# A change to a kernel

A Trainium2 kernel in raw Bass. Each change is traced through the code before it is run; then its result is given, and at the end why.

## The inputs

The reference program's inputs, by name, type and shape:

~~~text
x: float32 [32, 256, 512]
ctx_512: float32 [32, 256, 256]
L0_xattn_Wq: float32 [512, 512]
L0_xattn_bq: float32 [512]
L0_xattn_Wk: float32 [256, 512]
L0_xattn_bk: float32 [512]
L0_xattn_Wv: float32 [256, 512]
L0_xattn_bv: float32 [512]
L0_xattn_gamma: float32 [512]
L0_xattn_beta: float32 [512]
L1_xattn_Wq: float32 [512, 512]
L1_xattn_bq: float32 [512]
L1_xattn_Wk: float32 [256, 512]
L1_xattn_bk: float32 [512]
L1_xattn_Wv: float32 [256, 512]
L1_xattn_bv: float32 [512]
L1_xattn_Wo: float32 [512, 512]
L1_xattn_bo: float32 [512]
~~~

## The kernel

This version passes the check below. Parts that the changes do not touch are left out, as marked.

~~~python
from contextlib import ExitStack
import concourse.bass as bass
from concourse import mybir
F32 = mybir.dt.float32
F32R = mybir.dt.float32r
ALU = mybir.AluOpType
ACT = mybir.ActivationFunctionType
AX_X = mybir.AxisListType.X
P = 128
BANKS = 8
LOWEST = -3.4028235e38
EPS = 1e-6
FRONT = {"xT", "cT", "rb", "y", "s0", "rs", "wc", "pr"}
# ... lines 14 to 31 stand in the diff
    bank.update(zip(PREP0 + PREP1A + PREP1B + PREP1C, PREP_BANKS))
    return bank
BANK = place_banks()
def front_only(order):
    return [t for t in order if t[0] in FRONT]
def insert_after(order, tile, extra):
    at = order.index(tile) + 1
    return order[:at] + extra + order[at:]
# ... lines 40 to 52 stand in the diff
        n = 16 * (self.known // 2 + 1)
        return n if self.j is None else self.j * 16 + n
    def fill(self, tile):
        b = BANK[tile]
        def upto(order, end):
# ... lines 58 to 66 stand in the diff
    M, C = ctx.shape[1:]
    PAIRS = S // 2
    KD, KC = D // P, C // P
    J = 2 * T // P
    RT, RM = T // P, M // P
    SCALE = float(D) ** -0.5
    assert (T, M, D, C) == (256, 256, 512, 256) and wq0.shape == (D, D)
    x_rows = x.rearrange("s t d -> (s t) d")
    ctx_rows = ctx.rearrange("s m c -> (s m) c")
    out_rows = out.rearrange("s t d -> (s t) d")
    with ExitStack() as whole:
        def sb(name, shape, dt=F32, scope=whole):
            return scope.enter_context(nc.sbuf_tensor(name, shape, dt))
        def pair(name, shape, scope=whole):
            return sb(name + "_hi", shape, F32R, scope), sb(name + "_lo", shape, F32R, scope)
        def sem(name):
            return whole.enter_context(nc.semaphore(name))
        psum = [whole.enter_context(nc.psum_tensor(f"bank{b}", [P, 512], F32)) for b in range(BANKS)]
        ident = sb("ident", [P, P])
        ones_r = sb("ones_r", [P, P], F32R)
        WQK = [pair("wqk0", [P, KD, C]), pair("wqk1", [P, KD, C])]
        WV0 = pair("wv0", [P, KC, D])
        WVO = pair("wvo", [P, KC, D])
# ... lines 90 to 92 left out
        bv0_b = sb("bv0_b", [P, D])
        gamma_b = sb("gamma_b", [P, D])
        beta_b = sb("beta_b", [P, D])
        gamma_col, bv1_col = sb("gamma_col", [P, KD]), sb("bv1_col", [P, KD])
        gscale = sb("gscale", [P, KD])
        XN = [sb("x_even", [P, J, D]), sb("x_odd", [P, J, D])]
        ctxn = sb("ctxn", [P, J, C])
        XT = pair("xT", [P, KD, J * P])
        Y = pair("y", [P, KC, J * P])
        E0 = sb("e0", [P, 2, RM, T])
        N = sb("n", [P, J, D])
# ... lines 104 to 113 stand in the diff
        mv = sb("mv", [P, J, 2])
        var_eps = sb("var_eps", [P, J])
        rstd = sb("rstd", [P, J])
        waited = sb("waited", [P, 2])
        minus_half = sb("minus_half", [P, J])
        CT_even, CN_even = pair("cT_even", [P, KC, J * P]), pair("cn_even", [P, J, C])
        with ExitStack() as stage0:
            wq0_sb = sb("wq0_sb", [P, KD, D], scope=stage0)
            wk0_sb = sb("wk0_sb", [P, KC, D], scope=stage0)
            wv0_sb = sb("wv0_sb", [P, KC, D], scope=stage0)
            wqT0 = sb("wqT0", [P, KD, D], scope=stage0)
            wkT0 = sb("wkT0", [P, KD, C], scope=stage0)
        CT_odd, CN_odd = pair("cT_odd", [P, KC, J * P]), pair("cn_odd", [P, J, C])
        W = pair("w", [P, 2, RM, T])
        WC = pair("wc", [P, 2, KC, T])
        CT, CN = [CT_even, CT_odd], [CN_even, CN_odd]
        with ExitStack() as stage1:
            wq1_sb = sb("wq1_sb", [P, KD, D], scope=stage1)
# ... lines 132 to 136 left out
            wo1_sb = sb("wo1_sb", [P, KD, D], scope=stage1)
# ... lines 138 to 140 left out
            bq1_b = sb("bq1_b", [P, D], scope=stage1)
            bk1_b = sb("bk1_b", [P, D], scope=stage1)
# ... lines 143 to 145 left out
        Y1 = pair("y1", [P, KC, J * P])
        PT = pair("pt", [P, 2, RM, T])
        PC = pair("pc", [P, 2, KC, T])
        E1 = sb("e1", [P, 2, RT, M])
        R = sb("r", [P, J, D])
        filled = [sem(f"filled{b}") for b in range(BANKS)]
# ... lines 152 to 157 stand in the diff
        loaded = {n: sem(f"{n}_loaded") for n in
                  ("wk0", "wv0", "rows0", "rows1", "cols", "wq1", "wk1", "wv1", "wo1")}
# ... lines 160 to 169 stand in the diff
        stats_ready, mv_ready = sem("stats_ready"), sem("mv_ready")
        var_ready, rstd_ready, n_ready = sem("var_ready"), sem("rstd_ready"), sem("n_ready")
        prod_ready, r1_ready = sem("prod_ready"), sem("r1_ready")
        mx1_ready, top1_ready, neg1_ready, rinv1_ready = (sem("mx1_ready"), sem("top1_ready"),
                                                          sem("neg1_ready"), sem("rinv1_ready"))
        scaled_ready, resid_ready = sem("scaled_ready"), sem("resid_ready")
        block = whole.enter_context(nc.Block())
        def at(tile):
            return psum[BANK[tile]]
        def wait_filled(eng, it, name, k=0):
# ... lines 180 to 185 stand in the diff
                iteration(Iteration(PAIRS, 1, j))
                iteration(Iteration(PAIRS, 2, j))
            iteration(Iteration(PAIRS, PAIRS - 1))
            iteration(Iteration(PAIRS, PAIRS))
        @block.sync
        def _(sp):
            def known_early(it, value):
                if it.j is not None:
                    sp.compute_val(value)
                return value
            def rows_of(t, start):
                return t[bass.ds(start, J * P), :].rearrange("(j p) d -> p j d", p=P)
            def by_partition(v):
                return v.rearrange("(k p) -> p k", p=P)
            for k in range(KD):
                sp.dma_start(wq0_sb[:, k, :], wq0[k * P:(k + 1) * P, :]).then_inc(wq0_loaded[k], 16)
            sp.dma_start(wk0_sb[:], wk0.rearrange("(k p) e -> p k e", p=P)).then_inc(loaded["wk0"], 16)
            for t, v in ((bq0_b, bq0), (bk0_b, bk0)):
                sp.dma_start(t[:], v.partition_broadcast(P)).then_inc(loaded["rows0"], 16)
            sp.dma_start(XN[0][:], rows_of(x_rows, 0)).then_inc(x_loaded[0], 16)
            sp.dma_start(ctxn[:], rows_of(ctx_rows, 0)).then_inc(ctx_loaded, 16)
            sp.dma_start(wv0_sb[:], wv0.rearrange("(k p) e -> p k e", p=P)).then_inc(loaded["wv0"], 16)
            for t, v in ((bv0_b, bv0), (gamma_b, gamma), (beta_b, beta), (bo1_b, bo1)):
                sp.dma_start(t[:], v.partition_broadcast(P)).then_inc(rows_in_or_stored, 16)
            sp.dma_start(wq1_sb[:], wq1.rearrange("(k p) e -> p k e", p=P)).then_inc(loaded["wq1"], 16)
            for t, v in ((bq1_b, bq1), (bk1_b, bk1)):
                sp.dma_start(t[:], v.partition_broadcast(P)).then_inc(loaded["rows1"], 16)
            with nc.allow_non_contiguous_dma("two vectors, one element per partition"):
                for t, v in ((gamma_col, gamma), (bv1_col, bv1)):
                    sp.dma_start(t[:], by_partition(v)).then_inc(loaded["cols"], 16)
            sp.dma_start(wk1_sb[:], wk1.rearrange("(k p) e -> p k e", p=P)).then_inc(loaded["wk1"], 16)
            sp.dma_start(wv1_sb[:], wv1.rearrange("(k p) e -> p k e", p=P)).then_inc(loaded["wv1"], 16)
            sp.dma_start(wo1_sb[:], wo1.rearrange("(k p) e -> p k e", p=P)).then_inc(loaded["wo1"], 16)
            def iteration(it):
                more = it.j is not None or it.known < PAIRS - 1
                if more:
# ... lines 222 to 228 stand in the diff
                if more:
                    if it.back:
                        sp.wait_ge(n_ready, n_made)
                    sp.dma_start(XN[1 - it.parity][:], rows_of(x_rows, upcoming))\
                        .then_inc(x_loaded[1 - it.parity], 16)
# ... lines 234 to 245 stand in the diff
                n = it.fill((name, k))
                if it.j is not None or n > 1:
                    pe.wait_ge(emptied[BANK[name, k]], n - 1)
                return at((name, k))
            def end(mm, name, k=0):
                mm.then_inc(filled[BANK[name, k]], 1)
            def passes(w, m):
                return ((w[0], m[0]), (w[0], m[1]), (w[1], m[0]))
            def product(dst, terms, last=True, first=True):
                for n, (w, m) in enumerate(terms):
                    mm = pe.matmul(dst, w, m, start=first and n == 0, stop=last and n == len(terms) - 1)
                return mm
            def transposes(it, name, k, blocks):
                dst = begin(it, name, k)
# ... lines 260 to 262 left out
            def weight_products(it, L, wqT, wkT):
                for k in range(KD):
                    g, h = divmod(k, 2)
                    if h == 0:
                        dst = begin(it, f"wqk{L}", g)
                    for e in range(KD):
# ... lines 269 to 271 left out
                        mm = pe.matmul(dst[:, h * C:(h + 1) * C], wqT[:, e, k * P:(k + 1) * P], wkT[:, e, :],
                                       start=e == 0, stop=e == KD - 1)
                    if h == 1:
                        end(mm, f"wqk{L}", g)
            def spread(it, name, columns):
                transposes(it, name, 0, [columns[:, k:k + 1].to_broadcast([P, P]) for k in range(KD)])
            def transpose_kv(it, name, w, arrived):
                pe.wait_ge(arrived, 16)
                for g in range(2):
# ... lines 281 to 287 stand in the diff
                for k in range(KD):
                    pe.wait_ge(wq0_loaded[k], 16)
                    for e in range(KD):
                        mm = pe.transpose(at(("wqT0", e))[:, k * P:(k + 1) * P], wq0_sb[:, k, e * P:(e + 1) * P],
                                          ident[:])
                        if k == KD - 1:
                            end(mm, "wqT0", e)
                transpose_kv(it, "wkT0", wk0_sb, loaded["wk0"])
                weight_products(it, 0, wqT0, wkT0)
                pe.wait_ge(u_ready, 1)
                spread(it, "u0", terms[0])
            def prepare1a(it):
                pe.wait_ge(loaded["wq1"], 16)
                for e in range(KD):
                    transposes(it, "wqT1", e, [wq1_sb[:, k, e * P:(e + 1) * P] for k in range(KD)])
                transpose_kv(it, "wkT1", wk1_sb, loaded["wk1"])
            def prepare1b(it):
                transpose_kv(it, "wvT1", wv1_sb, loaded["wv1"])
                weight_products(it, 1, wqT1, wkT1)
                pe.wait_ge(dots_ready, (KD + KC + 1) + KD)
                spread(it, "q1", betaq)
# ... lines 309 to 325 stand in the diff
                for k in range(KD):
                    transposes(it, "xT", k, [xn[:, j, k * P:(k + 1) * P] for j in range(J)])
                pe.wait_ge(ctx_loaded, it.times(16, 16))
                for c in range(KC):
                    transposes(it, "cT", c, [ctxn[:, j, c * P:(c + 1) * P] for j in range(J)])
            def transpose_n(it):
                pe.wait_ge(n_ready, it.times(J, 0))
                for k in range(KD):
                    transposes(it, "nT", k, [N[:, j, k * P:(k + 1) * P] for j in range(J)])
            def project(it, name, source, wqk, src):
                dst = [begin(it, name, c) for c in range(KC)]
                for k in range(KD):
                    wait_emptied(pe, it, source, k)
                    for c in range(KC):
                        w = [h[:, k, c * P:(c + 1) * P] for h in wqk]
                        mm = product(dst[c][:], passes(w, [h[:, k, :] for h in src]),
                                     first=k == 0, last=k == KD - 1)
                        if k == KD - 1:
                            end(mm, name, c)
            def spread_r0(it):
                pe.wait_ge(r0s_ready, it.times(1, 1))
                spread(it, "rb", r0s)
            def scores0(it):
# ... lines 349 to 353 left out
                for b in range(2):
                    dst = begin(it, "s0", b)
# ... lines 356 to 364 left out
            def scores1(it):
                ct = CT[1 - it.parity]
                for c in range(KC):
                    wait_emptied(pe, it, "y1", c)
                for b in range(2):
                    dst = begin(it, "s1", b)
                    for tt in range(RT):
# ... lines 372 to 376 left out
                        mm = product(dst[:, tt * M:(tt + 1) * M], terms)
                    end(mm, "s1", b)
            def weigh(it, name, b, cn, probs):
                dst = begin(it, name, b)
                for ct in range(KC):
                    terms = []
                    for mt in range(RM):
                        terms += passes([h[:, b * RM + mt, ct * P:(ct + 1) * P] for h in cn],
                                        [h[:, b, mt, :] for h in probs])
# ... lines 386 to 405 stand in the diff
                    terms += passes([h[:, b, ct, tt * P:(tt + 1) * P] for h in left], [h[:, ct, :] for h in right])
                end(product(dst[:], terms), name, j)
            def iteration(it):
                begin_it = it.j is None and it.known == 0
                if begin_it:
                    prepare0(it)
                if it.front:
# ... lines 413 to 416 left out
                if it.back:
                    transpose_n(it)
                if it.front:
                    spread_r0(it)
                    scores0(it)
                if begin_it:
# ... lines 423 to 453 stand in the diff
        @block.scalar
        def _(act):
            def round_bank(it, name, k, dst, bias=None, scale=None):
                wait_filled(act, it, name, k)
                if bias is not None:
                    i = act.activation(dst, at((name, k))[:], ACT.Identity, bias=bias)
                elif scale is not None:
                    i = act.activation(dst, at((name, k))[:], ACT.Copy, scale=scale)
                else:
                    i = act.activation(dst, at((name, k))[:], ACT.Copy)
                i.then_inc(hi[name] if name in hi else prep_hi, 1)
            def prep_copy(it, name, k, dst, scale=1.0):
                wait_filled(act, it, name, k)
                src = at((name, k))[:, 0:dst.free_size()] if len(dst.shape) == 2 else at((name, k))[:]
                act.activation(dst, src, ACT.Copy, scale=scale).then_inc(emptied[BANK[name, k]], 1)
            def two(t, g):
                return t[:, 2 * g:2 * g + 2, :].rearrange("p k c -> p (k c)")
            def round_weights(it, L, k, scale):
                g, h = divmod(k, 2)
                wait_filled(act, it, f"wqk{L}", g)
                act.activation(WQK[L][0][:, k, :], at((f"wqk{L}", g))[:, h * C:(h + 1) * C], ACT.Copy,
                               scale=scale).then_inc(prep_hi, 1)
# ... lines 476 to 493 left out
            def cut_v0(it):
                act.wait_ge(loaded["wv0"], 16)
                act.activation(WV0[0][:], wv0_sb[:], ACT.Copy).then_inc(wv0_hi, 1)
            def prepare1c(it):
                prep_copy(it, "u1", 0, u_b[1][:])
                for c in range(KC):
                    round_bank(it, "wvo", c, WVO[0][:, c, :])
            def softmax0(it):
                for b in range(2):
                    act.wait_ge(neg0_ready, it.times(2, b + 1))
                    for mt in range(RM):
                        q = b * RM + mt
                        e = act.activation(E0[:, b, mt, :], E0[:, b, mt, :], ACT.Exp,
                                           bias=neg0[:, q:q + 1], accum_out=sum0[:, q:q + 1])
                    e.then_inc(exp0_ready, 1)
                for b in range(2):
                    act.wait_ge(rinv0_ready, it.times(2, b + 1))
                    for mt in range(RM):
                        q = b * RM + mt
                        act.activation(W[0][:, b, mt, :], E0[:, b, mt, :], ACT.Copy,
                                       scale=rinv0[:, q:q + 1]).then_inc(hi["w"], 1)
            def softmax1(it):
                for b in range(2):
                    act.wait_ge(neg1_ready, it.times(2, b - 1))
                    for tt in range(RT):
                        q = b * RT + tt
                        e = act.activation(E1[:, b, tt, :], at(("s1", b))[:, tt * M:(tt + 1) * M], ACT.Exp,
                                           bias=neg1[:, q:q + 1], accum_out=sum1[:, q:q + 1])
# ... lines 522 to 528 stand in the diff
                    act.activation(prod[j % 2][:], prod[j % 2][:], ACT.Copy,
                                   accum_out=r1[:, j:j + 1]).then_inc(r1_ready, 1)
            def halves(t, b):
                return t[:, b].rearrange("p k t -> p (k t)")
            def iteration(it):
                begin_it = it.j is None and it.known == 0
                if begin_it:
                    prepare0(it)
                if it.front:
# ... lines 538 to 541 left out
                    act.wait_ge(ctx_loaded, it.times(16, 16))
                    act.activation(CN[it.parity][0][:], ctxn[:], ACT.Copy).then_inc(hi["cn"], 1)
# ... lines 544 to 564 left out
                if it.front:
                    if begin_it:
                        act.wait_ge(rows_in_or_stored, 16 * ROWS)
# ... lines 568 to 583 left out
        def _(dve):
            rounded = {"prep": 0, "dots": 0}
            def low(it, name, k, dst, high, bias=None, scale=None, per=0, back=0):
                dve.wait_ge(hi[name], it.times(per, k + 1 - back * per))
# ... lines 588 to 592 left out
                i.then_inc(emptied[BANK[name, k]], 1)
            def low_weights(it, name, k, parts, bank_parts, scales):
                rounded["prep"] += len(parts)
                dve.wait_ge(prep_hi, rounded["prep"])
                for (high, lo), src, scale in zip(parts, bank_parts, scales):
                    i = dve.scalar_tensor_tensor(lo, src, scale, high.bitcast(F32), ALU.mult, ALU.subtract)
                i.then_inc(emptied[BANK[name, k]], 1)
            def low_wqk(it, L, scale_of):
                for g in range(KD // 2):
                    bank = at((f"wqk{L}", g))
# ... lines 603 to 617 left out
            def wk_bq(L, wk, bq, bk):
# ... lines 619 to 622 left out
                dve.tensor_scalar(ccol[L], dots[L][:, KD:], SCALE, None, ALU.mult).then_inc(c_ready, 1)
            def prepare0(it):
                for e in (1, 3):
                    wait_filled(dve, it, "wqT0", e)
                    dve.tensor_copy(wqT0[:, e, :], at(("wqT0", e))[:]).then_inc(emptied[BANK["wqT0", e]], 1)
                wait_filled(dve, it, "wkT0", 1)
                dve.tensor_copy(wkT0[:, 2:4, :].rearrange("p k c -> p (k c)"), at(("wkT0", 1))[:])\
                   .then_inc(emptied[BANK["wkT0", 1]], 1)
                dve.wait_ge(loaded["rows0"], 16 * 2)
                dve.wait_ge(loaded["wk0"], 16)
# ... lines 633 to 637 left out
                dve.tensor_scalar(terms[0][:, :KD], dots[0][:, :KD], SCALE, None, ALU.mult).then_inc(u_ready, 1)
                low_wqk(it, 0, lambda k: SCALE)
            def prepare1a(it):
                dve.wait_ge(loaded["cols"], 16 * 2)
                dve.tensor_scalar(gscale[:], gamma_col[:], SCALE, None, ALU.mult).then_inc(gscale_ready, 1)
            def cut_v0(it):
                dve.wait_ge(wv0_hi, 1)
                dve.tensor_tensor(WV0[1][:], wv0_sb[:], WV0[0][:].bitcast(F32), ALU.subtract).then_inc(wv0_ready, 1)
            def row_terms1(it):
                dve.wait_ge(loaded["wq1"], 16)
                dve.wait_ge(loaded["rows1"], 16 * 2)
# ... lines 649 to 651 left out
                dve.tensor_tensor(terms[1][:, :KD], dots[1][:, :KD], gscale[:], ALU.mult).then_inc(u_ready, 1)
            def beta_wq1(it):
                dve.wait_ge(rows_in_or_stored, 16 * ROWS)
                for e in range(KD):
                    wait_emptied(dve, it, "wqT1", e)
                    dot(betaq[:, e:e + 1], wqT1[:, e, :], beta_b[:])
                dots_done()
            def prepare1b(it):
                low_wqk(it, 1, lambda k: gscale[:, k:k + 1])
                wait_filled(dve, it, "q1")
                dve.tensor_tensor(bq1_b[:], at(("q1", 0))[:], bq1_b[:], ALU.add).then_inc(emptied[BANK["q1", 0]], 1)
            def column_terms1(it):
# ... lines 664 to 678 stand in the diff
                    wait_emptied(dve, it, "u0")
                for j in range(J):
                    if it.j is not None or it.known or j:
                        dve.wait_ge(r0_ready, it.times(J, j))
                    dve.tensor_tensor_reduce(RB[:], XN[it.parity][:, j, :], u_b[0][:], 1.0, 0.0, ALU.mult,
                                             ALU.add, r0[:, j:j + 1]).then_inc(r0_ready, 1)
                dve.wait_ge(r0_ready, it.times(J, J))
                dve.tensor_scalar(r0s[:], r0[:], ccol[0][:, KC:KC + 1], None, ALU.add).then_inc(r0s_ready, 1)
            def maxima0(it):
                for b in range(2):
                    if b == 0:
                        wait_emptied(dve, it, "rb")
                    wait_filled(dve, it, "s0", b)
                    dve.memset(waited[:, b:b + 1], 0.0)
                    for mt in range(RM):
# ... lines 694 to 697 left out
                        i.then_inc(*((emptied[BANK["s0", b]], 1) if mt == RM - 1 else (mx0_ready, 1)))
                    dve.wait_ge(mx0_ready, it.times(2, b + 1))
                    wait_emptied(dve, it, "s0", b)
                    q = slice(b * RM, (b + 1) * RM)
                    dve.tensor_scalar(neg0[:, q], mx0[:, q], -1.0, None, ALU.mult).then_inc(neg0_ready, 1)
            def maxima1(it):
                s = ccol[1][:, KC:KC + 1]
                dve.wait_ge(r1_ready, it.times(J, 0))
                for b in range(2):
                    wait_filled(dve, it, "s1", b)
                    q = slice(b * RT, (b + 1) * RT)
                    dve.tensor_reduce(mx1[:, q], at(("s1", b))[:].rearrange("p (t m) -> p t m", t=RT), AX_X,
                                      ALU.max).then_inc(mx1_ready, 1)
                    dve.wait_ge(mx1_ready, it.times(2, b - 1))
                    dve.scalar_tensor_tensor(top1[:, q], r1[:, q], s, mx1[:, q], ALU.add, ALU.add)\
                       .then_inc(top1_ready, 1)
                    dve.wait_ge(top1_ready, it.times(2, b - 1))
                    dve.scalar_tensor_tensor(neg1[:, q], r1[:, q], s, top1[:, q], ALU.add, ALU.subtract)\
                       .then_inc(neg1_ready, 1)
            def normalise0(it):
                for b in range(2):
                    dve.wait_ge(exp0_ready, it.times(2, b + 1))
                    q = slice(b * RM, (b + 1) * RM)
                    dve.reciprocal(rinv0[:, q], sum0[:, q]).then_inc(rinv0_ready, 1)
                for b in range(2):
                    for mt in range(RM):
                        q = b * RM + mt
                        dve.wait_ge(hi["w"], it.times(2 * RM, q + 1))
# ... lines 726 to 731 stand in the diff
                    wait_filled(dve, it, "pr", j)
                    dve.wait_ge(x_biased, it.times(J, j + 1))
                    dve.tensor_tensor(xn[:, j, :], at(("pr", j))[:], xn[:, j, :], ALU.add)\
                       .then_inc(emptied[BANK["pr", j]], 1)
                def statistics(j):
                    wait_emptied(dve, it, "pr", j)
                    dve.bn_stats(stats[:, j, :], xn[:, j, :]).then_inc(stats_ready, 1)
                def aggregate(b):
                    for j in range(b * RT, (b + 1) * RT):
                        dve.bn_aggr(mv[:, j, :], stats[:, j, :]).then_inc(mv_ready, 1)
                    dve.wait_ge(mv_ready, it.times(J, (b + 1) * RT))
                    q = slice(b * RT, (b + 1) * RT)
                    dve.tensor_scalar(var_eps[:, q], mv[:, q, 1], EPS, None, ALU.add).then_inc(var_ready, 1)
                def normalise(j):
# ... lines 746 to 756 stand in the diff
                    low(it, "pt", b, halves(PT[1], b), halves(PT[0], b), per=2, back=1)
                if it.front:
                    add(0)
                    statistics(0)
                    add(1)
                if it.back:
                    cut_pt(0)
                    cut_pt(1)
                if it.front:
# ... lines 766 to 771 stand in the diff
                    add(2)
                    aggregate(0)
                    statistics(2)
                if it.back:
                    cut_pc(0)
                if it.front:
                    if it.back:
                        wait_filled(dve, it, "nT", KD - 1)
                        dve.wait_ge(scaled_ready, it.times(J, 0))
                    normalise(0)
# ... lines 782 to 805 stand in the diff
                begin_it = it.j is None and it.known == 0
                if begin_it:
                    prepare0(it)
                if it.front:
                    for k in range(KD):
                        low(it, "xT", k, XT[1][:, k, :], XT[0][:, k, :], per=KD)
                    for c in range(KC):
                        low(it, "cT", c, CT[it.parity][1][:, c, :], CT[it.parity][0][:, c, :], per=KC)
# ... lines 814 to 831 left out
                if it.back:
                    for c in range(KC):
                        low(it, "y1", c, Y1[1][:, c, :], Y1[0][:, c, :], bias=ccol[1][:, c:c + 1], per=KC, back=1)
                if it.front:
                    wait_filled(dve, it, "rs")
                    for j in range(J):
                        q = slice(j * P, (j + 1) * P)
                        i = dve.tensor_tensor_reduce(halves(E0, 0)[:, q], at(("rs", 0))[:, q], ident[:], 1.0, 0.0, ALU.mult,
                                                     ALU.add, rs[:, j:j + 1])
                    i.then_inc(emptied[BANK["rs", 0]], 1)
                    for b in range(2):
# ... lines 843 to 848 stand in the diff
                if begin_it:
                    prepare1c(it)
            run(dve, iteration)
        @block.gpsimd
        def _(pool):
            pool.memset(ones_r[:].bitcast(F32), 1.0).then_inc(consts_ready, 1)
# ... lines 855 to 857 left out
                               pattern=[[-1, P]], channel_multiplier=1).then_inc(ident_ready, 1)
            pool.memset(minus_half[:], -0.5).then_inc(consts_ready, 1)
            pool.wait_ge(consts_ready, 2)
            def cut_ctx(it):
# ... lines 862 to 867 stand in the diff
                    q = slice(b * RT, (b + 1) * RT)
                    pool.tensor_tensor(rstd[:, q], var_eps[:, q], minus_half[:, q], ALU.pow).then_inc(rstd_ready, 1)
            def row_products(it, blocks):
                for j in blocks:
                    pool.wait_ge(n_ready, it.times(J, j + 1 - J))
# ... lines 873 to 891 stand in the diff
                if it.back:
                    row_products(it, (0, 1))
                    if it.front:
                        scale_n(it)
# ... lines 896 to 902 stand in the diff
                    add_beta(it, (2, 3))
                if it.front:
                    rstds(it)
            def guarded(it):
                if it.j is None and it.known == 0:
                    iteration(it)
                    wait_emptied(pool, it, "u1")
                    pool.wait_ge(beta_ready, 1)
# ... lines 911 to 931 left out
~~~

## The check

Each version is built for the chip and then run in the instruction-level simulator with its race detector on. The run must end, and the outputs must be finite and agree with the reference within bounds. A version can fail by a data race, a semaphore race, a deadlock, NaN or inf, wrong values, a read of memory that it has not written, or a refusal by the build. The simulator fills memory that was never written with NaN and refuses most reads of bytes that still belong to an earlier tile.

## Change 1, to the kernel above

~~~diff
--- before.py
+++ after.py
@@ -14,18 +14,18 @@
 def tiles(name, n):
     return [(name, k) for k in range(n)]
 STEADY = (tiles("xT", 4) + tiles("cT", 2) + tiles("y", 2) + tiles("nT", 4) + tiles("rb", 1) + tiles("s0", 2)
-          + tiles("y1", 2) + tiles("rs", 1) + tiles("wc", 2) + tiles("s1", 2) + tiles("pr", 2) + tiles("pt", 2)
+          + tiles("y1", 2) + [("wc", 0), ("rs", 0), ("wc", 1)] + tiles("s1", 2) + tiles("pr", 2) + tiles("pt", 2)
           + [("pr", 2), ("pc", 0), ("pr", 3), ("pc", 1)] + tiles("out", 4))
 PREP0 = tiles("wqT0", 4) + tiles("wkT0", 2) + tiles("wqk0", 2) + tiles("u0", 1)
 PREP1A = tiles("wqT1", 4) + tiles("wkT1", 2)
 PREP1B = tiles("wvT1", 2) + tiles("wqk1", 2) + tiles("q1", 1)
-PREP1C = tiles("u1", 1) + tiles("wvo", 2) + tiles("bo1", 1)
-PREP_BANKS = (7, 0, 1, 2, 3, 4, 5, 6, 7) + (0, 1, 2, 3, 4, 5) + (6, 7, 2, 3, 4) + (3, 6, 7, 4)
+PREP1C = tiles("u1", 1) + tiles("bo1", 1) + tiles("wvo", 2)
+PREP_BANKS = (7, 0, 1, 2, 3, 4, 5, 6, 7) + (0, 1, 2, 3, 4, 5) + (6, 7, 2, 3, 4) + (3, 4, 6, 7)
 def place_banks():
     bank, turn = {}, 0
     for t in STEADY:
         if t[0] in ("rb", "rs"):
-            bank[t] = (turn + (3 if t[0] == "rb" else 5)) % BANKS
+            bank[t] = (turn + (3 if t[0] == "rb" else 4)) % BANKS
         else:
             bank[t] = turn % BANKS
             turn += 1
@@ -40,13 +40,17 @@
 FIRST = insert_after(insert_after(insert_after(front_only(STEADY), ("y", 1), PREP1A), ("s0", 1), PREP1B),
                      ("pr", 3), PREP1C)
 FIRST = PREP0 + FIRST
-LAST = [t for t in STEADY if t[0] not in FRONT]
+LATE = ("late", 3)
+BANK[LATE] = 0
+BEFORE_LAST = [t for t in STEADY if t != ("out", 3)]
+LAST = insert_after([t for t in STEADY if t[0] not in FRONT], ("y1", 1), [LATE])
 class Iteration:
     def __init__(self, pairs, known, j=None):
         self.pairs, self.known, self.j = pairs, known, j
         self.front = j is not None or known < pairs
         self.back = j is not None or known > 0
         self.parity = known % 2
+        self.before_last, self.last = j is None and known == pairs - 1, j is None and known == pairs
     def times(self, per, plus):
         return self.known * per + plus if self.j is None else self.j * (2 * per) + (self.known * per + plus)
     def loads(self):
@@ -58,9 +62,11 @@
             return sum(1 for t in order[:end] if BANK[t] == b)
         if self.j is None and self.known == 0:
             return upto(FIRST, FIRST.index(tile) + 1)
-        order = LAST if self.j is None and self.known == self.pairs else STEADY
-        steady = upto(STEADY, len(STEADY))
-        return self.times(steady, upto(FIRST, len(FIRST)) - steady + upto(order, order.index(tile) + 1))
+        first, steady = upto(FIRST, len(FIRST)), upto(STEADY, len(STEADY))
+        if self.last:
+            before = first + (self.known - 2) * steady + upto(BEFORE_LAST, len(BEFORE_LAST))
+            return before + upto(LAST, LAST.index(tile) + 1)
+        return self.times(steady, first - steady + upto(STEADY, STEADY.index(tile) + 1))
 def two_cross_attentions(nc, x, ctx, wq0, bq0, wk0, bk0, wv0, bv0, gamma, beta,
                          wq1, bq1, wk1, bk1, wv1, bv1, wo1, bo1, out):
     S, T, D = x.shape
@@ -104,10 +110,11 @@
         rs = sb("rs", [P, J])
         prod = [sb("prod0", [P, D]), sb("prod1", [P, D])]
         bias2 = sb("bias2", [P, D])
+        w_lo_sum = Y[1][:, 0, :]
         r0 = sb("r0", [P, J])
         r0s = sb("r0s", [P, J])
         RB = sb("rb", [P, J * P])
-        bias = [prod[0], prod[1], bias2, RB]
+        bias = [prod[0][:], prod[1][:], bias2[:], RB[:]]
         mx0, neg0, sum0, rinv0 = (sb(n, [P, J]) for n in ("mx0", "neg0", "sum0", "rinv0"))
         r1, mx1, top1, neg1, sum1, rinv1 = (sb(n, [P, J]) for n in ("r1", "mx1", "top1", "neg1", "sum1", "rinv1"))
         stats = sb("stats", [P, J, 6])
@@ -152,6 +159,7 @@
         emptied = [sem(f"emptied{b}") for b in range(BANKS)]
         x_loaded = [sem("x_even_loaded"), sem("x_odd_loaded")]
         ctx_loaded = sem("ctx_loaded")
+        last_stored = sem("last_stored")
         ROWS = 4
         rows_in_or_stored = sem("rows_in_or_stored")
         wq0_loaded = [sem(f"wq0_block{k}_loaded") for k in range(KD)]
@@ -160,10 +168,10 @@
         ident_ready, consts_ready, zeroed = sem("ident_ready"), sem("consts_ready"), sem("zeroed")
         wv0_hi, wv0_ready, gscale_ready = sem("wv0_rounded"), sem("wv0_ready"), sem("gscale_ready")
         dots_ready, u_ready, c_ready = sem("dots_ready"), sem("u_ready"), sem("c_ready")
-        beta_ready = sem("beta_ready")
+        bvwo_ready, beta_ready = sem("bvwo_ready"), sem("beta_ready")
         prep_hi = sem("prep_hi")
         hi = {n: sem(f"{n}_hi_ready") for n in ("xT", "cT", "cn", "y", "w", "wc", "nT", "y1", "pt", "pc")}
-        cn_lo, w_lo = sem("cn_lo_ready"), sem("w_lo_ready")
+        cn_lo, w_lo, w_lo_added = sem("cn_lo_ready"), sem("w_lo_ready"), sem("w_lo_added")
         r0_ready, r0s_ready, exp0_ready = sem("r0_ready"), sem("r0s_ready"), sem("exp0_ready")
         mx0_ready, neg0_ready, rinv0_ready = sem("mx0_ready"), sem("neg0_ready"), sem("rinv0_ready")
         bias_ready, x_biased = sem("bias_ready"), sem("x_biased")
@@ -180,6 +188,9 @@
             eng.wait_ge(filled[BANK[name, k]], it.fill((name, k)))
         def wait_emptied(eng, it, name, k=0):
             eng.wait_ge(emptied[BANK[name, k]], it.fill((name, k)))
+        before_last = Iteration(PAIRS, PAIRS - 1)
+        def residual_of(it):
+            return XN[1 - before_last.parity] if it.last else R
         def run(eng, iteration):
             iteration(Iteration(PAIRS, 0))
             with eng.Fori(0, (PAIRS - 2) // 2) as j:
@@ -222,7 +233,7 @@
                     upcoming = known_early(it, it.times(J * P, J * P))
                     cT_filled = known_early(it, it.fill(("cT", KC - 1)))
                     cn_cut = known_early(it, it.times(1, 1))
-                if it.back:
+                if it.back and not it.last:
                     finished = known_early(it, it.times(J * P, -J * P))
                     n_made = known_early(it, it.times(J, 0))
                     out_made = [known_early(it, it.fill(("out", j))) for j in range(J)]
@@ -234,12 +245,22 @@
                     sp.wait_ge(filled[BANK["cT", KC - 1]], cT_filled)
                     sp.wait_ge(cn_lo, cn_cut)
                     sp.dma_start(ctxn[:], rows_of(ctx_rows, upcoming)).then_inc(ctx_loaded, 16)
-                if it.back:
+                if it.back and not it.before_last and not it.last:
                     for j in range(J):
                         sp.wait_ge(emptied[BANK["out", j]], out_made[j])
                     sp.dma_start(rows_of(out_rows, finished), R[:]).then_inc(rows_in_or_stored, 16)
+                if it.last:
+                    for j in range(J - 1):
+                        wait_emptied(sp, before_last, "out", j)
+                    wait_emptied(sp, it, *LATE)
+                    sp.dma_start(rows_of(out_rows, (PAIRS - 2) * J * P), R[:]).then_inc(rows_in_or_stored, 16)
+                    for j in range(J):
+                        wait_emptied(sp, it, "out", j)
+                        start = ((PAIRS - 1) * J + j) * P
+                        sp.dma_start(out_rows[start:start + P, :], residual_of(it)[:, j, :]).then_inc(last_stored, 16)
             run(sp, iteration)
-            sp.wait_ge(rows_in_or_stored, 16 * (ROWS + PAIRS))
+            sp.wait_ge(rows_in_or_stored, 16 * (ROWS + PAIRS - 1))
+            sp.wait_ge(last_stored, 16 * J)
         @block.tensor
         def _(pe):
             def begin(it, name, k=0):
@@ -281,7 +302,7 @@
                     transposes(it, name, g, [w[:, c, e * P:(e + 1) * P]
                                              for e in (2 * g, 2 * g + 1) for c in range(KC)])
             def warm_up():
-                for _ in range(8):
+                for _ in range(5):
                     pe.matmul(psum[0][:], ones_r[:], ones_r[:, 0:1].to_broadcast([P, 512]), start=True, stop=True)
             def prepare0(it):
                 pe.wait_ge(ident_ready, 2)
@@ -309,17 +330,16 @@
             def prepare1c(it):
                 pe.wait_ge(u_ready, 2)
                 spread(it, "u1", terms[1])
+                pe.wait_ge(bvwo_ready, 3)
+                dst = begin(it, "bo1")
+                end(product(dst[:], [(ones_r[:].bitcast(F32), wq1_sb[:, 0, :])]), "bo1")
                 for g in range(2):
                     wait_emptied(pe, it, "wvT1", g)
                 pe.wait_ge(loaded["wo1"], 16)
-                pe.wait_ge(loaded["cols"], 16 * 2)
                 for c in range(KC):
                     dst = begin(it, "wvo", c)
                     end(product(dst[:, :D], [(wvT1[:, h, c * P:(c + 1) * P], wo1_sb[:, h, :])
                                              for h in range(KD)]), "wvo", c)
-                dst = begin(it, "bo1")
-                end(product(dst[:, :D], [(bv1_col[:, h:h + 1].to_broadcast([P, P]), wo1_sb[:, h, :])
-                                         for h in range(KD)]), "bo1")
             def transpose_inputs(it):
                 xn = XN[it.parity]
                 pe.wait_ge(x_loaded[it.parity], it.loads())
@@ -386,20 +406,22 @@
                     mm = product(dst[:, ct * T:(ct + 1) * T], terms)
                 end(mm, name, b)
             def weigh0(it, b):
+                pe.wait_ge(w_lo, it.times(2 * RM, (b + 1) * RM))
                 if b == 0:
                     pe.wait_ge(cn_lo, it.times(1, 1))
                 weigh(it, "wc", b, CN[it.parity], W)
             def row_sums(it):
-                pe.wait_ge(w_lo, it.times(2 * RM, 2 * RM))
+                pe.wait_ge(w_lo_added, it.times(1, 1))
                 dst = begin(it, "rs")
-                end(product(dst[:], [(ones_r[:], h[:, :, mt, :]) for mt in range(RM) for h in W]), "rs")
+                end(product(dst[:], [(ones_r[:], W[0][:, :, mt, :]) for mt in range(RM)] + [(ones_r[:], w_lo_sum)]),
+                    "rs")
             def transpose_probs(it, b):
                 wait_emptied(pe, it, "s1", b)
                 transposes(it, "pt", b, [E1[:, b, tt, mt * P:(mt + 1) * P] for mt in range(RM) for tt in range(RT)])
-            def apply(it, name, source, j, left, right):
+            def apply(it, name, j, source, left, right):
                 b, tt = divmod(j, RT)
                 if tt == 0:
-                    wait_emptied(pe, it, source, b)
+                    wait_emptied(pe, before_last if name == "late" else it, source, b)
                 dst = begin(it, name, j)
                 terms = []
                 for ct in range(KC):
@@ -423,31 +445,33 @@
                     prepare1b(it)
                 if it.back:
                     project(it, "y1", "nT", WQK[1], NT)
-                if it.front:
+                if it.last:
+                    apply(it, *LATE, "pc", PC, WVO)
+                if it.front:
+                    weigh0(it, 0)
                     row_sums(it)
-                    weigh0(it, 0)
                     weigh0(it, 1)
                 if it.back:
                     scores1(it)
                 if it.front:
                     if begin_it:
                         pe.wait_ge(wv0_ready, 1)
-                    apply(it, "pr", "wc", 0, WC, WV0)
-                    apply(it, "pr", "wc", 1, WC, WV0)
+                    apply(it, "pr", 0, "wc", WC, WV0)
+                    apply(it, "pr", 1, "wc", WC, WV0)
                 if it.back:
                     transpose_probs(it, 0)
                     transpose_probs(it, 1)
                 for b in range(2):
                     if it.front:
-                        apply(it, "pr", "wc", 2 + b, WC, WV0)
+                        apply(it, "pr", 2 + b, "wc", WC, WV0)
                     if it.back:
                         wait_emptied(pe, it, "pt", b)
                         weigh(it, "pc", b, CN[1 - it.parity], PT)
                 if begin_it:
                     prepare1c(it)
                 if it.back:
-                    for j in range(J):
-                        apply(it, "out", "pc", j, PC, WVO)
+                    for j in range(J - 1 if it.before_last else J):
+                        apply(it, "out", j, "pc", PC, WVO)
             pe.wait_ge(consts_ready, 1)
             warm_up()
             run(pe, iteration)
@@ -522,7 +546,7 @@
                     e.then_inc(emptied[BANK["s1", b]], 1)
             def bias_of_rows(it, j):
                 wait_emptied(act, it, "rs")
-                act.activation(bias[j][:], bv0_b[:], ACT.Copy, scale=rs[:, j:j + 1]).then_inc(bias_ready, 1)
+                act.activation(bias[j], bv0_b[:], ACT.Copy, scale=rs[:, j:j + 1]).then_inc(bias_ready, 1)
             def row_terms(it, blocks):
                 for j in blocks:
                     act.wait_ge(prod_ready, it.times(J, j + 1 - J))
@@ -664,15 +688,16 @@
                 wait_emptied(dve, it, "q1")
                 dve.wait_ge(loaded["wk1"], 16)
                 wk_bq(1, wk1_sb, bq1_b, bk1_b)
-            def prepare1c(it):
-                for c in range(KC):
-                    low_weights(it, "wvo", c, [[h[:, c, :] for h in WVO]], [at(("wvo", c))[:]], [1.0])
+            def finish_beta(it):
                 wait_filled(dve, it, "bo1")
                 dve.wait_ge(rows_in_or_stored, 16 * ROWS)
                 dve.tensor_tensor(bo1_b[:], at(("bo1", 0))[:, 0:D], bo1_b[:], ALU.add)\
                    .then_inc(emptied[BANK["bo1", 0]], 1)
                 wait_emptied(dve, it, "bo1")
                 dve.tensor_tensor(beta_b[:], beta_b[:], bo1_b[:], ALU.add).then_inc(beta_ready, 1)
+            def prepare1c(it):
+                for c in range(KC):
+                    low_weights(it, "wvo", c, [[h[:, c, :] for h in WVO]], [at(("wvo", c))[:]], [1.0])
             def row_terms0(it):
                 dve.wait_ge(x_loaded[it.parity], it.loads())
                 if it.j is None and it.known == 0:
@@ -726,6 +751,12 @@
                         dve.scalar_tensor_tensor(W[1][:, b, mt, :], E0[:, b, mt, :], rinv0[:, q:q + 1],
                                                  W[0][:, b, mt, :].bitcast(F32), ALU.mult, ALU.subtract)\
                            .then_inc(w_lo, 1)
+            def output(it, j, name="out", pair_of=None):
+                wait_filled(dve, it, name, j)
+                dve.wait_ge(resid_ready, (pair_of or it).times(J, j + 1 - J))
+                r = residual_of(pair_of or it)
+                dve.scalar_tensor_tensor(r[:, j, :], at((name, j))[:], rinv1[:, j:j + 1], r[:, j, :],
+                                         ALU.mult, ALU.add).then_inc(emptied[BANK[name, j]], 1)
             def norm_and_output(it):
                 xn = XN[it.parity]
                 def add(j):
@@ -746,11 +777,6 @@
                     dve.wait_ge(rstd_ready, it.times(2, j // RT + 1))
                     dve.tensor_scalar(N[:, j, :], xn[:, j, :], mv[:, j, 0:1], rstd[:, j:j + 1], ALU.subtract,
                                       ALU.mult).then_inc(n_ready, 1)
-                def output(j):
-                    wait_filled(dve, it, "out", j)
-                    dve.wait_ge(resid_ready, it.times(J, j + 1 - J))
-                    dve.scalar_tensor_tensor(R[:, j, :], at(("out", j))[:], rinv1[:, j:j + 1], R[:, j, :],
-                                             ALU.mult, ALU.add).then_inc(emptied[BANK["out", j]], 1)
                 def cut_pc(b):
                     low(it, "pc", b, halves(PC[1], b), halves(PC[0], b), per=2, back=1)
                 def cut_pt(b):
@@ -766,6 +792,8 @@
                     statistics(1)
                 if it.back:
                     wait_emptied(dve, it, "s1", 1)
+                    if it.last:
+                        wait_emptied(dve, it, *LATE)
                     dve.reciprocal(rinv1[:], sum1[:]).then_inc(rinv1_ready, 1)
                 if it.front:
                     dve.wait_ge(stats_ready, it.times(J, RT))
@@ -782,24 +810,33 @@
                     normalise(1)
                     add(3)
                     statistics(3)
+                if it.before_last:
+                    dve.wait_ge(stats_ready, it.times(J, J))
+                    aggregate(1)
                 if it.back:
                     cut_pc(1)
-                    dve.wait_ge(rinv1_ready, it.times(1, 0))
-                    output(0)
-                if it.front:
-                    dve.wait_ge(stats_ready, it.times(J, J))
-                    if it.back:
-                        output(1)
-                    aggregate(1)
-                if it.back:
-                    if not it.front:
-                        output(1)
-                    output(2)
-                if it.front:
+                if it.before_last:
                     normalise(2)
                     normalise(3)
                 if it.back:
-                    output(3)
+                    dve.wait_ge(rinv1_ready, it.times(1, 0))
+                    output(it, 0)
+                    if it.front and not it.before_last:
+                        dve.wait_ge(stats_ready, it.times(J, J))
+                    output(it, 1)
+                if it.front and not it.before_last:
+                    if not it.back:
+                        dve.wait_ge(stats_ready, it.times(J, J))
+                    aggregate(1)
+                    if not it.back:
+                        finish_beta(it)
+                if it.back:
+                    output(it, 2)
+                if it.front and not it.before_last:
+                    normalise(2)
+                    normalise(3)
+                if it.back and not it.before_last:
+                    output(it, 3)
             def halves(t, b):
                 return t[:, b].rearrange("p k t -> p (k t)")
             def iteration(it):
@@ -843,6 +880,8 @@
                         low(it, "wc", b, halves(WC[1], b), halves(WC[0], b), per=2)
                 if begin_it:
                     column_terms1(it)
+                if it.last:
+                    output(it, J - 1, "late", before_last)
                 if it.back:
                     maxima1(it)
                 norm_and_output(it)
@@ -862,6 +901,16 @@
                 pool.wait_ge(hi["cn"], it.times(1, 1))
                 pool.tensor_tensor(CN[it.parity][1][:], ctxn[:], CN[it.parity][0][:].bitcast(F32), ALU.subtract)\
                     .then_inc(cn_lo, 1)
+            def bv_wo():
+                pool.wait_ge(loaded["wo1"], 16)
+                pool.wait_ge(loaded["cols"], 16 * 2)
+                pool.wait_ge(u_ready, 2)
+                pool.tensor_tensor(wq1_sb[:], wo1_sb[:], bv1_col[:].unsqueeze(2).to_broadcast([P, KD, D]), ALU.mult)\
+                    .then_inc(bvwo_ready, 1)
+                for half in (2, 1):
+                    pool.wait_ge(bvwo_ready, 3 - half)
+                    pool.tensor_tensor(wq1_sb[:, 0:half, :], wq1_sb[:, 0:half, :], wq1_sb[:, half:2 * half, :],
+                                       ALU.add).then_inc(bvwo_ready, 1)
             def rstds(it):
                 for b in range(2):
                     pool.wait_ge(var_ready, it.times(2, b + 1))
@@ -873,19 +922,27 @@
                     if j >= 2:
                         pool.wait_ge(r1_ready, it.times(J, j - 1 - J))
                     pool.tensor_tensor(prod[j % 2][:], N[:, j, :], u_b[1][:], ALU.mult).then_inc(prod_ready, 1)
+            def add_w_lo(it):
+                pool.wait_ge(w_lo, it.times(2 * RM, 2 * RM))
+                pool.tensor_tensor(w_lo_sum.rearrange("p (b t) -> p b t", b=2), W[1][:, :, 0, :].bitcast(F32),
+                                   W[1][:, :, 1, :].bitcast(F32), ALU.add).then_inc(w_lo_added, 1)
             def add_bias(it):
                 xn = XN[it.parity]
                 for j in range(J):
                     pool.wait_ge(bias_ready, it.times(J, j + 1))
-                    pool.tensor_tensor(xn[:, j, :], bias[j][:], xn[:, j, :], ALU.add).then_inc(x_biased, 1)
+                    pool.tensor_tensor(xn[:, j, :], bias[j], xn[:, j, :], ALU.add).then_inc(x_biased, 1)
             def scale_n(it):
-                pool.wait_ge(rows_in_or_stored, it.times(16, 16 * (ROWS - 1)))
+                if not it.last:
+                    pool.wait_ge(rows_in_or_stored, it.times(16, 16 * (ROWS - 1)))
+                r = residual_of(it)
                 for j in range(J):
-                    pool.tensor_tensor(R[:, j, :], N[:, j, :], gamma_b[:], ALU.mult).then_inc(scaled_ready, 1)
+                    pool.wait_ge(n_ready, it.times(J, j + 1 - J))
+                    pool.tensor_tensor(r[:, j, :], N[:, j, :], gamma_b[:], ALU.mult).then_inc(scaled_ready, 1)
             def add_beta(it, blocks):
+                r = residual_of(it)
                 for j in blocks:
                     pool.wait_ge(scaled_ready, it.times(J, j + 1 - J))
-                    pool.tensor_tensor(R[:, j, :], R[:, j, :], beta_b[:], ALU.add).then_inc(resid_ready, 1)
+                    pool.tensor_tensor(r[:, j, :], r[:, j, :], beta_b[:], ALU.add).then_inc(resid_ready, 1)
             def iteration(it):
                 if it.front:
                     cut_ctx(it)
@@ -896,7 +953,12 @@
                     row_products(it, (2, 3))
                     if not it.front:
                         scale_n(it)
+                if it.front:
+                    add_w_lo(it)
+                if it.back:
                     add_beta(it, (0, 1))
+                if it.j is None and it.known == 0:
+                    bv_wo()
                 if it.front:
                     add_bias(it)
                 if it.back:
~~~

### Trace

1. The hunks, in order.
- Tile order: `rs` moves between `wc` 0 and 1, with offset 4. `bo1` moves before `wvo`, and the preparation banks follow.
- `LATE` in bank 0, `BEFORE_LAST`, `LAST`, and `fill` for the last iteration.
- `w_lo_sum` aliases `Y[1][:, 0, :]`; `bias` holds APs. New semaphores are `last_stored`, `bvwo_ready` and `w_lo_added`.
- `residual_of`: R, or in the last iteration the even x buffer.
- SP: the store of the pair before the last is delayed, and four row-block stores use `last_stored`.
- PE: five warm-ups; `bo1` from `wq1_sb`; `weigh0(0)` before `row_sums`; the late apply.
- DVE: `finish_beta`, `output`, and a new order in the next-to-last iteration.
- Pool: `bv_wo`, `add_w_lo`, `scale_n` waits, `residual_of`.

2. Banks. xT 0-3, cT 4-5, y 6-7, nT 0-3, rb (12+3)%8=7, s0 4-5, y1 6-7, wc0 0. For rs, turn is 17 and (17+4)%8=5. Then wc1 1, s1 2-3, pr0/1 4-5, pt 6-7, pr2 0, pc0 1, pr3 2, pc1 3, out 4-7. Bank 5 runs cT1, s0_1, rs, pr1, out1, a sequence that each `begin` gates with `emptied`. The preparation banks map u1 to 3, bo1 to 4 and wvo to 6, 7, matching the reordered list.

3. Fill counts at the end. For `last`, known=PAIRS, and full steady iterations are 1..PAIRS-2, hence `(self.known - 2) * steady`, plus BEFORE_LAST without out3. Bank 7 then goes from pt1 to y1_1 of the last iteration. PE issues `range(J - 1 if it.before_last else J)` and DVE omits `output(it, 3)`, so both agree. Bank 0 in LAST holds nT0 then LATE. PE issues LATE after y1 and DVE empties nT0 first.

4. Does the late product read intact operands? `apply(it, *LATE, "pc", PC, WVO)` gives j=3, b=1, tt=1, so there is no new wait. Out2 of the next-to-last iteration had tt=0 and waited for pc 1. PC is rewritten only after the last iteration's pc is filled, which follows LATE on PE, where the Trainium skill's TensorE page says matmuls complete in program order. Closed.

5. Late output. The wait is `before_last.times(4, 0)` = 4(PAIRS-1), exactly the residual increments of iterations 1..PAIRS-1. It uses R and the old `rinv1[:, 3:4]`. The new `reciprocal` comes after `wait_emptied(dve, it, *LATE)`. Pool writes the even x buffer in the last iteration, so R is not overwritten.

6. Is the even x buffer free? PAIRS is even by the loop form, so `before_last.parity` is 1 and `residual_of` gives XN[0]. Its last input use is iteration PAIRS-2; the load issued there targets XN[1], and iteration PAIRS-1 loads nothing. `scale_n` waits for n_ready 4(PAIRS-1)+j+1, a DVE increment from the next iteration, after every XN[0] read on DVE. The PE reads precede the xT cuts. Pool's own `add_bias` accesses were consumed by DVE through `x_biased`. Closed.

7. Stores. Pool in iteration k waits 16k+48. At k=PAIRS-1 this is the four rows plus stores 1..PAIRS-2. The delayed store brings the total to 16(ROWS+PAIRS-1), as the final wait asks. It waits for out0, out1, out2 and LATE. Each last block waits for its own out tile, and 4×16 meets `last_stored`. Row starts are PAIRS-2 and PAIRS-1 pairs, right for both.

8. `w_lo_sum`. Pool waits for `w_lo` 4k+4, which needs exp0, neg0 and both s0 fills, so PE has finished reading Y. PE waits for `w_lo_added` before `rs`. DVE waits for rs filled before its next y cut and its next W[1] cut, protecting both the PE read of Y and the Pool read of W. The shape is [P,2,256] into [P,512], in the same (b,t) order as `W[0][:, :, mt, :]`. Both matmul operands are F32R, and Pool already writes F32R in CN. The sum equals the old four-term sum apart from rounding of tiny low parts. `weigh0` waits for 2 or 4 low cuts, enough for its b.

9. Can `add_w_lo` close a cycle? Pool runs it after `row_products(2, 3)`, which need r1_ready for blocks 0 and 1 of the old pair from ACT. If ACT waited for wc1 before those row terms, a cycle would form. The ACT order stands in lines 544 to 583, left out; nothing printed shows a cycle. In the printed lines wc0 needs only `w_lo`, and `hi["w"]` does not need Pool's `add_w_lo` of the same iteration.

10. `bv_wo` overwrites `wq1_sb`. Its PE readers, the wqT1 transposes, precede s0 on PE and so precede `w_lo`, which Pool has waited for. The DVE row terms precede the second `u_ready`. The wo1 and cols loads are waited for. The adds wait for 1 then 2, and PE for 3. Block 0 becomes the sum over four h; `ones_r[:].bitcast(F32)` sums partitions, giving bv1 times wo1 for 512 columns. Both operands are fp32, and Pool touches SBUF only.

11. First-iteration progress. DVE runs `add` for all pr tiles, then `aggregate(1)`, then `finish_beta`, which waits for bo1. PE reaches bo1 after pr3 and u1; bank 4 was emptied by `add(0)`, and bank 3 by the wqk1 cut. Pool runs `bv_wo` before `add_bias` and needs u_ready 2 there. The call place of `row_terms1` is left out; the printed chain gives no cycle. The wvo tiles are not needed by `finish_beta`.

12. Does `beta_ready` still protect the stage1 bytes? R, Y1, PT, PC and E1 reuse stage1 space. By size R lies at 44-52 KiB, past wvT1 and wo1_sb. Formerly bo1 followed wvo, so `beta_ready` implied that the wvo matmuls were done; now it does not. DVE's n_ready also comes before its prepare1c. Pool in iteration 1 writes R in `scale_n`. However, Pool's iteration 1 begins with `cut_ctx`, which waits for `hi["cn"]` = 2. ACT makes that increment in iteration 1, after iteration 0's `prepare1c`, whose `round_bank(it, "wvo", c, ...)` waited for both wvo fills. The PE reads of wo1_sb and wvT1 are therefore complete. Closed by `pool.wait_ge(hi["cn"], it.times(1, 1))`.

13. DVE order in the next-to-last iteration: `normalise(2)` now precedes the outputs. N[2] and N[3] readers are nT (waited), `scale_n` (`scaled_ready`) and `row_products(2, 3)`, which Pool ran before the `rstds` that normalise waits for. `rstds` needs var_ready, given by the earlier `aggregate(1)`, and add_beta, which needs no output. No cycle.

14. Weighing. Counts, banks, aliases and reuse agree in the printed lines. The riskiest new access is Pool's first write of R over stage1 bytes, closed by the `hi["cn"]` wait in `cut_ctx`. What remains open is the unseen ACT order of step 9. The forecast is a pass.

Verdict before the run: it passes the check (chance of passing: 81 in 100).

### Result

The version passed the check.

## Why change 1 passed

A near version failed with a data race:

~~~text
RaceCondition: Single-core race (core 0)
READ(n) without proper synchronization with prior op WRITE(n) which is DVE instruction #118, but this READ is only synchronized with DVE instructions through #117.
Prior Instruction I-2284 : DVE TensorScalarPtr wait:S[rstd_ready]>=2 out=[dt.float32@n_set+1024:[[2048, 128], [1, 512]]] in=[dt.float32@x_even_set+1024:[[2048, 128], [1, 512]], dt.float32@mv_set+4:[[8, 128], [1, 1]], dt.float32@rstd_set+2:[[4, 128], [1, 1]]] op0=AluOpType.subtract reverse0=False op1=AluOpType.mult reverse1=False apply_transpose=False is_tensor_scalar_addr=False is_scalar_tensor_tensor=False is_tensor_tensor_scan=False negate_second_output=False  update:S[n_ready]++1
[cut]
~~~

From that version to this one:

~~~diff
--- before.py
+++ after.py
@@ -937,4 +937,5 @@
                 r = residual_of(it)
                 for j in range(J):
+                    pool.wait_ge(n_ready, it.times(J, j + 1 - J))
                     pool.tensor_tensor(r[:, j, :], N[:, j, :], gamma_b[:], ALU.mult).then_inc(scaled_ready, 1)
             def add_beta(it, blocks):
~~~

The easiest place to break is Pool's read of `N` in `scale_n` in iteration 1. Before the change, `beta_ready` came from DVE's `prepare1c`, after `norm_and_output`, so Pool's `pool.wait_ge(beta_ready, 1)` also covered `normalise(2)` and `normalise(3)`. Now `finish_beta(it)` stands between `aggregate(1)` and those two calls. `row_products(it, (0, 1))` waits only for `n_ready` 1 and 2. The `rows_in_or_stored` wait is 16+48=64, the four row loads alone, and orders no normalise.

The added `pool.wait_ge(n_ready, it.times(J, j + 1 - J))` waits for 1, 2, 3, 4 in iteration 1, one per block read. Without it the near version raced. The message's write is at `n_set+1024`, block 2, from `x_even_set`, with `S[rstd_ready]>=2`: iteration 0's `normalise(2)`. The reader was synchronized only through DVE #117, likely the `beta_ready` addition just before #118; the message does not name the reader, likely `scale_n`.

In middle iterations from 2 on, the store wait still implies out 3 and thus `normalise(3)`. In the last, `row_products(it, (2, 3))` precedes `scale_n`. The deciding rule, from the code and the message, is that a read on another engine needs a wait that covers its writer: one reaching the writer's own increment, or a later one that implies it.

On a chip. No chip run of this version is shown, and a pass in the simulator leaves that open.

The trace in hindsight. The forecast was right, but its reasons close the real risk only in part. No step's conclusion is false, but step 9 is wrong that wc0 needs only `w_lo`: for b == 0 `weigh0` also waits for `cn_lo`, which Pool's `cut_ctx` raises. That is harmless here, because `cut_ctx` stands before `add_w_lo` in the same Pool iteration. Step 6 recounted the new wait as 4(PAIRS-1)+j+1, correctly, but used it only to free the even x buffer. Step 12 saw that moving `bo1` weakened `beta_ready`, yet followed only stage1 bytes and never asked about `N` blocks 2 and 3 in iteration 1. Step 14 accordingly names another access as riskiest. Step 9 left ACT's order open; the pass settles that no deadlock arises there in the simulator. Step 12 also rests on the unprinted place of ACT's `prepare1c` call, step 11 on that of `row_terms1`, and step 3 on the unprinted emptying of nT0.

To carry over. When a signal such as `beta_ready` is moved earlier on its engine, list every later write on that engine that its waiters were also relying on, and check each such read, first trip included, for a wait of its own.
